# A change to a kernel

A Trainium2 kernel in raw Bass. Each change is traced through the code before it is run; then its result is given, and at the end why.

## The inputs

From the reference program:

~~~python
kernel_name = 'mk_flamingo_gated_d2_seqx_r8_63ba83'
~~~

The reference program's inputs, by name, type and shape:

~~~text
x: float32 [64, 64, 128]
ctx_1024: float32 [64, 64, 128]
g_xattn: float32 [2]
g_ffn: float32 [2]
L0_xattn_Wq: float32 [128, 128]
L0_xattn_bq: float32 [128]
L0_xattn_Wk: float32 [128, 128]
L0_xattn_bk: float32 [128]
L0_xattn_Wv: float32 [128, 128]
L0_xattn_bv: float32 [128]
L0_ffn_centroids: float32 [8, 128]
L0_ffn_ln_g: float32 [8, 128]
L0_ffn_ln_b: float32 [8, 128]
L0_ffn_w1: float32 [8, 512, 128]
L0_ffn_b1: float32 [8, 512]
L0_ffn_w2: float32 [8, 128, 512]
L0_ffn_b2: float32 [8, 128]
L1_xattn_Wq: float32 [128, 128]
L1_xattn_bq: float32 [128]
L1_xattn_Wk: float32 [128, 128]
L1_xattn_bk: float32 [128]
L1_xattn_Wv: float32 [128, 128]
L1_xattn_bv: float32 [128]
L1_ffn_wg_red: float32 [16, 128]
L1_ffn_wg: float32 [8, 16]
L1_ffn_w1: float32 [8, 128, 512]
L1_ffn_b1: float32 [8, 512]
L1_ffn_w2: float32 [8, 512, 128]
L1_ffn_b2: float32 [8, 128]
~~~

## The kernel

This version passes the check below. Parts that the changes do not touch are left out, as marked.

~~~python
from contextlib import ExitStack
import concourse.bass as bass
from concourse import mybir
F32 = mybir.dt.float32
BF16 = mybir.dt.bfloat16
I32 = mybir.dt.int32
ALU = mybir.AluOpType
ACT = mybir.ActivationFunctionType
X_AXIS = mybir.AxisListType.X
P = 128
# ... lines 11 to 17 stand in the diff
def build(nc, t, out):
    B, S, D = t["x"].shape
    E = t["L0_ffn_centroids"].shape[0]
    F = t["W2_0"].shape[1] // E
    R = t["L1_ffn_wg_red"].shape[0]
    TOK = B * S
    TILES = TOK // P
    GT = 4
    G = TILES // GT
    W = GT * D
    SEQ = W // S
    FC = F // P
    ST = TILES + E - 1
    SW = F + FC + 2
    KW = S + E
# ... lines 33 to 42 stand in the diff
    out_rows = out.rearrange("b s d -> (b s) d")
    sorted_rows = [nc.dram_tensor(f"sorted_rows{l}", [(DUMMY + 1) * P, RW], F32, kind="Internal").ap() for l in range(2)]
    x2_rows = nc.dram_tensor("x2_rows", [TOK, D], F32, kind="Internal").ap()
    with ExitStack() as ctx:
        def sb(name, shape, dt=F32):
            return ctx.enter_context(nc.sbuf_tensor(name, shape, dt))
        def sem(name):
            return ctx.enter_context(nc.semaphore(name))
        X = sb("X", [P, TILES, D])
        ROW = sb("ROW", [P, TILES, RW])
        ctxT = sb("ctxT", [P, TOK])
        W2 = [sb(f"W2_{l}", [P, E * F]) for l in range(2)]
# ... lines 55 to 67 stand in the diff
        ident = sb("ident", [P, P])
        before, ones_b = sb("before", [P, P], BF16), sb("ones_b", [P, P], BF16)
        ones = sb("ones", [P, P])
# ... lines 71 to 80 left out
        V0 = [sb(f"V0{i}", [P, GT, VW]) for i in range(2)]
        K1 = sb("K1", [P, G * SEQ, KW])
        V1 = sb("V1", [P, TILES, VW])
# ... lines 84 to 104 left out
        eid, blk = sb("eid", [1, ST], I32), sb("blk", [1, ST], I32)
# ... lines 106 to 112 left out
        bank = [ctx.enter_context(nc.psum_tensor(f"bank{i}", [P, 512], F32)) for i in range(6)]
        pO = ctx.enter_context(nc.psum_tensor("pO", [P, 2, 512], F32))
        pT, pS, pK, pV, pP = bank[0], bank[1], bank[2], bank[3:5], bank[5]
        pS3 = pS[:, 0:GT * KW].rearrange("p (j c) -> p j c", j=GT)
# ... lines 117 to 130 stand in the diff
        s_S, s_max, s_exp, s_PT, s_pTc, s_PV, s_x1 = (
# ... lines 132 to 137 stand in the diff
        s_dve = sem("s_dve")
        s_stage = [sem(f"s_stage{i}") for i in range(NS)]
        s_row = [sem(f"s_row{i}") for i in range(NR)]
        s_hat, s_rt, s_rtc, s_h, s_hTc, s_y, s_yb, s_out = (
            sem(n) for n in ("s_hat", "s_rt", "s_rtc", "s_h", "s_hTc", "s_y", "s_yb", "s_out"))
        s_done = [sem(f"s_done{i}") for i in range(NO)]
        N_CONST = 19
        block = ctx.enter_context(nc.Block())
        def n(l, g):
            return l * G + g + 1
        def nb_(l, b):
            return l * NB + b + 1
        def wait_group(eng, semaphore, l, g):
            if n(l, g) >= 1:
                eng.wait_ge(semaphore, n(l, g))
# ... lines 153 to 156 left out
        def batch_after(g):
            return next((b for b, (t0, t1) in enumerate(BATCHES) if t1 == (g + 1) * GT), None)
        def load_table(eng, table, s0, top_value):
            return nc.values_load_multi_w_load_instructions(
                table[0:1, s0:s0 + CHUNK], engines=[eng.engine], min_val=0, max_val=top_value,
                skip_runtime_bounds_check_because="the tile table is clamped by a min on the chip")[1]
        @block.sync
        def _(sp):
            def load_x(l, g):
                src = x_rows if l == 0 else x2_rows
                sp.dma_start(X[:, tiles_of(g), :], src[g * W:(g + 1) * W, :].rearrange("(j p) d -> p j d", p=P)
                             ).then_inc(s_x[g], 16)
# ... lines 169 to 182 stand in the diff
                             ).then_inc(s_w2[l], 16)
            sp.wait_ge(s_const, N_CONST)
            for l in range(2):
                sp.dma_start(sorted_rows[l][DUMMY * P:(DUMMY + 1) * P, :], pad_rows[:, :]).then_inc(s_dummy, 16)
            def fill_pads(l):
                sp.wait_ge(s_toti, l + 1)
# ... lines 189 to 191 left out
                for e in range(E):
                    sp.dma_start(sorted_rows[l][bass.ds(ends[e], P), :], pad_rows[:, :]).then_inc(s_fill, 16)
            def mlp(l):
                sp.wait_ge(s_eid, l + 1)
                experts, blocks = {}, {}
                def load_stage(s):
                    if s % CHUNK == 0:
                        for k, value in enumerate(load_table(sp, eid, s, E - 1)):
                            experts[s + k] = value
                    if l == 1 or s >= NS:
# ... lines 202 to 228 stand in the diff
                               else 16 * 2 * len(range(i, ST, NO)))
            fill_pads(0)
# ... lines 231 to 238 left out
        def _(pool):
            pool.memset(ident[:, :], 0.0).then_inc(s_ident, 1)
            pool.memset(minus_half[:, :, :], -0.5).then_inc(s_const, 1)
            pool.wait_ge(s_ident, 1)
            pool.affine_select(out=ident[:, :], in_=ident[:, :], compare_op=ALU.not_equal, fill=1.0, base=0,
                               pattern=[[-1, P]], channel_multiplier=1).then_inc(s_ident, 1)
            pool.memset(ones[:, :], 1.0).then_inc(s_const, 1)
            pool.memset(inv_d[:, :], 1.0 / D).then_inc(s_const, 1)
            pool.wait_ge(s_const, 3)
            def pow_a(l, g):
                pool.wait_ge(s_stA, n(l, g))
# ... lines 250 to 259 stand in the diff
            pow_a(0, 2)
            pool.memset(before[:, :], 1.0).then_inc(s_const, 1)
            pool.memset(ones_b[:, :], 1.0).then_inc(s_const, 1)
            pool.iota(iota_e[:, :], [[1, E]], base=-E, channel_multiplier=0,
                      allow_small_or_imprecise_dtypes=True).then_inc(s_const, 1)
            pool.iota(base[:, :, :], [[0, BMAX], [REGION, E]], base=0, channel_multiplier=0,
                      allow_small_or_imprecise_dtypes=True).then_inc(s_const, 1)
            pool.memset(oh[0][:, 0, :], 0.0).then_inc(s_const, 1)
            pool.memset(pad_rows[:, :], 0.0).then_inc(s_const, 1)
            pool.wait_ge(s_const, 13)
            pool.affine_select(out=before[:, :], in_=before[:, :], compare_op=ALU.is_gt, fill=0.0, base=0,
                               pattern=[[1, P]], channel_multiplier=-1).then_inc(s_const, 1)
            pool.memset(pad_rows[:, ID:ID + 1].bitcast(I32), EMPTY).then_inc(s_const, 1)
            pool.iota(ROW[:, :, ID:RW].bitcast(I32), [[P, TILES], [0, RW - ID]], base=0, channel_multiplier=1
                      ).then_inc(s_const, 1)
            pool.iota(to_count[:, :], [[-REGION * P, E]], base=P - 1, channel_multiplier=0,
                      allow_small_or_imprecise_dtypes=True).then_inc(s_const, 1)
# ... lines 277 to 282 stand in the diff
                if l == 0:
                    pool.tensor_tensor(rB[:, :, t0:t1], pinB[:, :, t0:t1], minus_half[:, :, 0:t1 - t0], ALU.pow
                                       ).then_inc(s_powB, 1)
# ... lines 286 to 310 stand in the diff
                                        bass.IndirectOffsetOnAxis(ap=rows[s % NR][:, ID:ID + 1].bitcast(I32), axis=0),
                                        ob[s % NO][:, :], None, bounds_check=TOK - 1, oob_is_err=False
                                        ).then_inc(s_done[s % NO], 16)
            for l in range(2):
                attention(l)
                for s in range(ST):
                    scatter_out(l, s)
# ... lines 318 to 341 stand in the diff
                    wait_group(act, s_S, 0, g - 2)
                    act.wait_ge(s_mtc, 1)
                    to = K0[g % 2][:, :, 0:S]
                else:
                    act.wait_ge(s_mtc, 2)
# ... lines 347 to 360 stand in the diff
                    act.wait_ge(s_powB, nb_(0, b))
                    act.copy(ROW[:, t0:t1, C0], rB[:, 1, t0:t1])
                    act.activation(ROW[:, t0:t1, C2], rB[:, 0, t0:t1], ACT.Identity, bias=ones[:, 0:1],
                                   scale=tanh_g[:, 2:3])
                    act.wait_ge(s_z, nb_(0, b))
                    act.activation(th[:, t0:t1], zz[:, t0:t1], ACT.Tanh, scale=0.5).then_inc(s_cact_th, 1)
                    act.wait_ge(s_cact_th, b + 1)
                    act.activation(ROW[:, t0:t1, C4], th[:, t0:t1], ACT.Identity, bias=half_g[:, 0:1],
                                   scale=half_g[:, 0:1]).then_inc(s_cact, 1)
                else:
                    act.wait_ge(s_z, nb_(1, b))
                    act.activation(ge[:, t0:t1, :], gd[:, t0:t1, :], ACT.Exp).then_inc(s_cact, 1)
# ... lines 373 to 378 stand in the diff
                        for j in range(GT):
                            tt = c * GT + j
                            ins = act.activation(xn[c % 2][:, j, :], X[:, tt, :], ACT.Identity,
# ... lines 382 to 388 stand in the diff
                        for j in range(GT):
                            tt = i * GT + j
                            act.activation(pr[i % 2][:, j, :], pS3[:, j, 0:S], ACT.Exp, bias=nmx[:, tt:tt + 1])
# ... lines 392 to 397 stand in the diff
                        if l == 0 and i < 2:
                            act.wait_ge(s_const, N_CONST)
                        pP3 = pP[0:S, :].rearrange("p (j c) -> p j c", j=GT)
                        for h in range(2):
# ... lines 402 to 428 stand in the diff
                    at = l * ST + s
                    act.wait_ge(s_h, at + 1)
                    if at >= 3:
                        act.wait_ge(s_y, at - 2)
                    for c in range(FC):
                        part = slice(c * P, (c + 1) * P)
                        ins = act.activation(hT[s % 3][:, part], pH[s % 3][:, part], func,
                                             bias=stage[s % NS][:, F + c:F + c + 1])
# ... lines 437 to 445 stand in the diff
        def _(dve):
            chain = [0]
# ... lines 448 to 451 left out
            def after(value):
                dve.wait_ge(s_dve, value)
# ... lines 454 to 460 stand in the diff
                                              ALU.mult, ALU.add))
                dve.tensor_scalar(wqp[l][:, :], wq, nb[:, l:l + 1], D ** -0.5 if l == 0 else 1.0,
                                  ALU.add, ALU.mult).then_inc(s_wqp, 1)
            def prep_center():
                dve.wait_ge(s_ident, 2)
                dve.tensor_scalar(center[:, :], ident[:, :], -1.0 / D, None, ALU.add).then_inc(s_center, 1)
            def gate_norm():
                dve.tensor_tensor(wsq[0:R, :], pack[1][0:R, GATE:GATE + E], pack[1][0:R, GATE:GATE + E], ALU.mult
                                  ).then_inc(s_wsq, 1)
                dve.wait_ge(s_nsq, 1)
                dve.tensor_scalar(nsq[:, :], pO[:, 1, 0:E], GATE_EPS ** 2, None, ALU.max).then_inc(s_nmax, 1)
            def gate_scale():
                dve.wait_ge(s_rn, 1)
# ... lines 474 to 480 stand in the diff
                        ins = dve.tensor_copy(K0[i][:, :, S:KW], gc[0][:, :].unsqueeze(1).to_broadcast([P, SEQ, E]))
# ... lines 482 to 487 stand in the diff
                    ins = dve.bn_stats(bnA[:, tt, :], X[:, tt, :])
                link(ins)
                for tt in range(g * GT, (g + 1) * GT):
                    ins = dve.bn_aggr(mvA[:, tt, :], bnA[:, tt, :])
                link(ins)
                dve.tensor_scalar(pinA[:, tiles_of(g)], mvA[:, tiles_of(g), 1], EPS, None, ALU.add).then_inc(s_stA, 1)
            def shift_a(l, g):
                part = tiles_of(g)
                dve.wait_ge(s_powA, n(l, g))
                dve.scalar_tensor_tensor(nmA[:, part], mvA[:, part, 0], -1.0, rA[:, part], ALU.mult, ALU.mult
                                         ).then_inc(s_nm, 1)
# ... lines 499 to 505 left out
            def route_pick(l, b):
                t0, t1 = BATCHES[b]
# ... lines 508 to 530 left out
            def route_slot(l, b):
                t0, t1 = BATCHES[b]
# ... lines 533 to 538 left out
            def route_columns(l, b):
                t0, t1 = BATCHES[b]
                k = t1 - t0
                sl = slice(t0, t1)
                te = [P, k, E]
                mean = mvB[:, sl, 0]
                root = mark(dve.tensor_tensor(rAi[:, sl], pinA[:, sl], rA[:, sl], ALU.mult))
                dve.wait_ge(s_powB, nb_(l, b))
                if l == 0:
                    ready = mark(dve.tensor_tensor(zt[:, sl], top[:, sl], rB[:, 0, sl], ALU.mult))
                    dve.tensor_tensor(ROW[:, sl, C1], mean, rB[:, 1, sl], ALU.mult)
                    after(ready)
                    dve.tensor_tensor(zz[:, sl], zt[:, sl], rAi[:, sl], ALU.mult).then_inc(s_z, 1)
                    dve.scalar_tensor_tensor(ROW[:, sl, C3], mean, tanh_g[:, 2:3], rB[:, 0, sl], ALU.mult, ALU.mult
                                             ).then_inc(s_cols, 1)
                else:
                    ready = mark(dve.tensor_tensor(gd[:, sl, :], lg[:, sl, :], top[:, sl].unsqueeze(2).to_broadcast(te),
                                                   ALU.subtract))
                    after(root)
                    link(dve.tensor_tensor(zt[:, sl], rAi[:, sl], ROW[:, sl, C0], ALU.mult))
                    after(ready)
                    dve.tensor_tensor(gd[:, sl, :], gd[:, sl, :], zt[:, sl].unsqueeze(2).to_broadcast(te), ALU.mult
                                      ).then_inc(s_z, 1)
                    dve.tensor_tensor(ROW[:, sl, C1], mean, ROW[:, sl, C0], ALU.mult)
            def route_score(l, b):
                t0, t1 = BATCHES[b]
# ... lines 565 to 569 left out
            def residual(l, i):
# ... lines 571 to 577 left out
                for j in range(GT):
                    tt = i * GT + j
# ... lines 580 to 582 left out
            def tile_table(l):
# ... lines 584 to 596 left out
                link(dve.tensor_tensor(jump[:, :, :], past[:, :, :], skip[:, :].unsqueeze(1).to_broadcast(te), ALU.mult))
                link(dve.reduce_sum(blk_f[:, :], jump[:, :, :], X_AXIS))
# ... lines 599 to 640 stand in the diff
            def mlp(l):
                dve.wait_ge(s_w2[l], 32)
                experts = {}
                def make_hat(s):
                    at = l * ST + s
                    r = rows[s % NR]
                    dve.wait_ge(s_row[s % NR], 16 * uses(l, s, NR))
                    if at >= 3:
                        dve.wait_ge(s_rt, at - 2)
                    dve.tensor_scalar(hat[s % 3][:, :], r[:, 0:D], r[:, C0:C0 + 1], r[:, C1:C1 + 1],
                                      ALU.mult, ALU.subtract).then_inc(s_hat, 1)
                def make_rT(s):
                    at = l * ST + s
# ... lines 654 to 664 left out
                def make_out(s):
                    at = l * ST + s
# ... lines 667 to 694 left out
        def _(pe):
            def prep_mt(l):
                pe.wait_ge(s_wqp, l + 1)
                if l == 1:
                    pe.wait_ge(s_mtc, 1)
# ... lines 700 to 717 stand in the diff
                pe.matmul(pO[:, 1, E:2 * E], pack[1][0:R, EXTRA:EXTRA + D], pack[1][0:R, GATE:GATE + E],
                          start=True, stop=True).then_inc(s_nsq, 1)
            def project_k(l, g):
                if l == 0:
                    pe.wait_ge(s_ctx[g], 16)
                pe.wait_ge(s_mtc, l + 1)
                wait_group(pe, s_kc, l, g - 1)
# ... lines 725 to 739 stand in the diff
                wait_group(pe, s_xTc, l, g - 1)
                for j in range(GT):
                    ins = pe.transpose(pT[:, j * P:(j + 1) * P], xn[g % 2][:, j, :], ident[:, :])
                ins.then_inc(s_T, 1)
            def scores(l, g):
                pe.wait_ge(s_xTc, n(l, g))
# ... lines 746 to 752 stand in the diff
                wait_group(pe, s_exp, l, g - 1)
                done = [b for b, (_, t1) in enumerate(BATCHES) if t1 <= (g - 1) * GT]
                if done or l == 1:
                    pe.wait_ge(s_slot, nb_(l, done[-1]) if done else NB)
                if l == 1 and g == 0:
                    pe.wait_ge(s_eid, 1)
                for j in range(GT):
                    for h in range(2):
                        at = j * P + h * S
                        q = 2 * j + h
                        keys = K0[g % 2][:, q, :] if l == 0 else K1[:, g * SEQ + q, :]
                        ins = pe.matmul(pS[h * S:(h + 1) * S, j * KW:(j + 1) * KW], xnT[g % 2][:, at:at + S], keys,
                                        start=True, stop=True)
                ins.then_inc(s_S, 1)
            def turn_probs(l, g):
                pe.wait_ge(s_exp, n(l, g))
                wait_group(pe, s_pTc, l, g - 1)
                if (l, g) == (0, 0):
                    pe.wait_ge(s_mtc, 2)
                for j in range(GT):
                    ins = pe.transpose(pP[0:S, j * P:(j + 1) * P], pr[g % 2][:, j, :], ident[:, :])
                ins.then_inc(s_PT, 1)
            def weigh_values(l, g):
                pe.wait_ge(s_pTc, n(l, g))
                pe.wait_ge(s_vc, g + 1 if l == 0 else 2 * G)
# ... lines 778 to 783 stand in the diff
                                    start=True, stop=True)
                ins.then_inc(s_PV, 1)
            def ranks(l, b):
                t0, t1 = BATCHES[b]
                k = t1 - t0
                pe.wait_ge(s_oh, nb_(l, b))
                wait_group(pe, s_exp, l, min(t1 // GT, G - 1))
                if l * (NB - 1) + b >= 1:
                    pe.wait_ge(s_acc, l * (NB - 1) + b)
# ... lines 793 to 804 left out
                if b == NB - 1:
                    tot = pT[:, 0:E]
                    pe.wait_ge(s_xTc, n(l, G - 1))
                    pe.matmul(tot, ones_b[:, :], base[:, 0, :], start=True, stop=False)
# ... lines 809 to 853 stand in the diff
                    pe.wait_ge(s_hat, at + 1)
                    if at >= 2:
                        pe.wait_ge(s_rtc, at - 1)
                    pe.transpose(pX[s % 2][:, 0:P], hat[s % 3][:, :], ident[:, :]).then_inc(s_rt, 1)
                def first_product(s):
                    at = l * ST + s
                    pe.wait_ge(s_rtc, at + 1)
                    pe.wait_ge(s_stage[s % NS], 16 * uses(l, s, NS))
# ... lines 862 to 867 left out
                def second_product(s):
                    at = l * ST + s
# ... lines 870 to 879 left out
                for i in range(-3, ST):
# ... lines 881 to 883 left out
                        first_product(i + 2)
# ... lines 885 to 893 stand in the diff
        "L0_xattn_Wq", "L0_xattn_bq", "L0_xattn_Wk", "L0_xattn_bk", "L0_xattn_Wv", "L0_xattn_bv",
# ... lines 895 to 898 left out
def _laid_out(inputs):
    import numpy as _np
    a = {name: _np.asarray(inputs[name]) for name in _INS}
# ... lines 902 to 908 stand in the diff
            pack[:, at:at + d] = a[f"L{l}_xattn_W{m}"]
# ... lines 910 to 915 stand in the diff
        else:
# ... lines 917 to 936 left out
    for name, laid in _laid_out(inputs).items():
# ... lines 938 to 944 left out
~~~

## The check

Each version is built for the chip and then run in the instruction-level simulator with its race detector on. The run must end, and the outputs must be finite and agree with the reference within bounds. A version can fail by a data race, a semaphore race, a deadlock, NaN or inf, wrong values, a read of memory that it has not written, or a refusal by the build. The simulator fills memory that was never written with NaN and refuses most reads of bytes that still belong to an earlier tile.

## Change 1, to the kernel above

~~~diff
--- before.py
+++ after.py
@@ -11,7 +11,7 @@
 EPS = 1e-5
 GATE_EPS = 1e-4
 EMPTY = 8192
-WQ, WK, WV, WVT, BQ, BK, BV, BVROW, GATE, EXTRA = 0, 128, 256, 384, 512, 513, 514, 515, 643, 651
+WQ, WK, BQ, BK, GAINS, WV, WVT, BV, BVROW, GATE, EXTRA = 0, 128, 256, 257, 258, 262, 390, 518, 519, 647, 655
 PACK = EXTRA + P
 C0, C1, C2, C3, C4, ID = range(P, P + 6)
 RW = P + 8
@@ -33,10 +33,10 @@
     VW = D + E + 1
     REGION = TILES + 1
     DUMMY = E * REGION
-    BATCHES = [(0, 8), (8, 16), (16, 24), (24, 28), (28, 32)]
+    BATCHES = [(0, 8), (8, 16), (16, 20), (20, 24), (24, 28), (28, 32)]
     NB = len(BATCHES)
     BMAX = 8
-    NS, NR, NO = 6, 8, 4
+    NS, NR, NO = 6, 12, 4
     CHUNK = 13
     assert D == P and S * 2 == P and GT * TILES == P and ST % CHUNK == 0
     x_rows = t["x"].rearrange("b s d -> (b s) d")
@@ -55,13 +55,13 @@
         B2 = [sb(f"B2_{l}", [P, E * D]) for l in range(2)]
         stage = [sb(f"stage{i}", [P, SW]) for i in range(NS)]
         pack = [sb(f"pack{l}", [P, PACK]) for l in range(2)]
-        graw, tanh_g, half_g = sb("graw", [P, 4]), sb("tanh_g", [P, 4]), sb("half_g", [P, 1])
+        tanh_g, half_g = sb("tanh_g", [P, 4]), sb("half_g", [P, 1])
         wsum, nb = sb("wsum", [P, 2]), sb("nb", [P, 2])
         wqp = [sb(f"wqp{l}", [P, D]) for l in range(2)]
         MT = [sb(f"MT{l}", [P, D]) for l in range(2)]
         kb = sb("kb", [P, 2])
         WvX = [sb(f"WvX{l}", [P, D + E]) for l in range(2)]
-        bvx = [sb(f"bvx{l}", [1, 2 * (D + E)]) for l in range(2)]
+        biasx = [sb(f"biasx{l}", [P, D + E]) for l in range(2)]
         center = sb("center", [P, P])
         gc = [sb(f"gc{l}", [P, E]) for l in range(2)]
         wsq, nsq, rn, gt = sb("wsq", [P, E]), sb("nsq", [P, E]), sb("rn", [P, E]), sb("gt", [P, E])
@@ -117,14 +117,13 @@
         pR0 = 320
         pX, pH = (bank[0], bank[5]), bank[2:5]
         s_pack = [sem(f"s_pack{l}") for l in range(2)]
-        s_g = sem("s_g")
         s_x = [sem(f"s_xin{g}") for g in range(G)]
         s_ctx = [sem(f"s_ctxin{g}") for g in range(G)]
         s_w2 = [sem(f"s_w2{l}") for l in range(2)]
         s_const, s_ident = sem("s_const"), sem("s_ident")
         s_dummy = sem("s_dummy")
-        s_tanh, s_center, s_wqp, s_mt, s_mtc, s_gc, s_gcc, s_wvg, s_wvx, s_kgate = (
-            sem(n) for n in ("s_tanh", "s_center", "s_wqp", "s_mt", "s_mtc", "s_gc", "s_gcc", "s_wvg", "s_wvx", "s_kgate"))
+        s_tanh, s_center, s_wqp, s_mt, s_mtc, s_gc, s_gcc, s_wvg, s_wvx, s_biasx, s_kgate = (
+            sem(n) for n in ("s_tanh", "s_center", "s_wqp", "s_mt", "s_mtc", "s_gc", "s_gcc", "s_wvg", "s_wvx", "s_biasx", "s_kgate"))
         s_wsq, s_nsq, s_nmax, s_rn, s_gt = (sem(n) for n in ("s_wsq", "s_nsq", "s_nmax", "s_rn", "s_gt"))
         s_stA, s_powA, s_nm, s_xn, s_T, s_xTc = (sem(n) for n in ("s_stA", "s_powA", "s_nm", "s_xn", "s_T", "s_xTc"))
         s_K, s_kc, s_V, s_vc = (sem(n) for n in ("s_K", "s_kc", "s_V", "s_vc"))
@@ -132,6 +131,7 @@
             sem(n) for n in ("s_S", "s_max", "s_exp", "s_PT", "s_pTc", "s_PV", "s_x1"))
         s_pinB, s_powB, s_oh, s_rank, s_slot, s_z, s_cact, s_cols = (
             sem(n) for n in ("s_pinB", "s_powB", "s_oh", "s_rank", "s_slot", "s_z", "s_cact", "s_cols"))
+        s_pack0b = sem("s_pack0b")
         s_cact_th, s_acc = sem("s_cact_th"), sem("s_acc")
         s_sc = [sem(f"s_sc{i}") for i in range(4)]
         s_tot, s_toti, s_eid, s_fill = sem("s_tot"), sem("s_toti"), sem("s_eid"), sem("s_fill")
@@ -169,14 +169,13 @@
             def load_ctx(g):
                 sp.dma_start(ctxT[:, g * W:(g + 1) * W], t["ctxT"][:, g * W:(g + 1) * W]).then_inc(s_ctx[g], 16)
             load_x(0, 0)
+            load_ctx(0)
             load_x(0, 1)
-            load_ctx(0)
+            load_ctx(1)
             sp.dma_start(pack[1][:, :], t["pack1"]).then_inc(s_pack[1], 16)
-            load_x(0, 2)
-            for g in range(1, G):
+            for g in range(2, G):
+                load_x(0, g)
                 load_ctx(g)
-                if g + 2 < G:
-                    load_x(0, g + 2)
             for l in range(2):
                 sp.dma_start(W2[l][:, :], t[f"W2_{l}"]).then_inc(s_w2[l], 16)
                 sp.dma_start(B2[l][:, :], t[f"L{l}_ffn_b2"].rearrange("e d -> (e d)").partition_broadcast(P)
@@ -202,27 +201,30 @@
                         sp.wait_ge(s_hTc, l * ST + s - NS + 1)
                     sp.dma_start(stage[s % NS][:, :], t[f"EX_{l}"][bass.ds(experts[s] * P, P), :]
                                  ).then_inc(s_stage[s % NS], 16)
+                def load_blocks(s):
+                    for k, value in enumerate(load_table(sp, blk, s, DUMMY)):
+                        blocks[s + k] = value
                 def load_rows(s):
-                    if s % CHUNK == 0:
-                        for k, value in enumerate(load_table(sp, blk, s, DUMMY)):
-                            blocks[s + k] = value
+                    if s % CHUNK == 0 and s:
+                        load_blocks(s)
                     if s >= NR:
                         sp.wait_ge(s_done[(s - NR) % NO], 16 * uses(l, s - NR, NO))
                     sp.dma_start(rows[s % NR][:, :], sorted_rows[l][bass.ds(blocks[s] * P, P), :]
                                  ).then_inc(s_row[s % NR], 16)
                 for s in range(NS):
                     load_stage(s)
+                load_blocks(0)
                 for i in range(4):
                     sp.wait_ge(s_sc[i], 16 * (l + 1) * TILES // 4)
                 sp.wait_ge(s_fill, 16 * E * (l + 1))
                 sp.wait_ge(s_dummy, 32)
                 for s in range(NR):
                     load_rows(s)
-                for s in range(NS, ST + 2):
+                for s in range(NS, ST + 3):
                     if s < ST:
                         load_stage(s)
-                    if NR <= s + 2 < ST:
-                        load_rows(s + 2)
+                    if NR <= s + 3 < ST:
+                        load_rows(s + 3)
             def all_done(l):
                 for i in range(NO):
                     sp.wait_ge(s_done[i], 16 * (l + 1) * len(range(i, ST, NO)) if l == 0
@@ -250,10 +252,10 @@
                 part = tiles_of(g)
                 pool.tensor_tensor(rA[:, part], pinA[:, part], minus_half[:, 0, 0:GT], ALU.pow).then_inc(s_powA, 1)
             pow_a(0, 0)
+            pow_a(0, 1)
             pool.memset(prT[0][:, :, :], 0.0).then_inc(s_const, 1)
             for i in range(2):
                 pool.memset(V0[i][:, :, VW - 1:VW], 1.0).then_inc(s_const, 1)
-            pow_a(0, 1)
             pool.wait_ge(s_nmax, 1)
             pool.tensor_tensor(rn[:, :], nsq[:, :], minus_half[:, 0, 0:E], ALU.pow).then_inc(s_rn, 1)
             pool.memset(prT[1][:, :, :], 0.0).then_inc(s_const, 1)
@@ -277,6 +279,8 @@
             pool.iota(iota_s[:, :], [[1, ST]], base=0, channel_multiplier=0,
                       allow_small_or_imprecise_dtypes=True).then_inc(s_const, 1)
             pool.memset(V1[:, :, VW - 1:VW], 1.0).then_inc(s_const, 1)
+            for g in range(3, G):
+                pow_a(0, g)
             def pow_b(l, b):
                 t0, t1 = BATCHES[b]
                 pool.wait_ge(s_pinB, nb_(l, b))
@@ -286,25 +290,30 @@
                 else:
                     pool.tensor_tensor(ROW[:, t0:t1, C0], pinB[:, 0, t0:t1], minus_half[:, 0, 0:t1 - t0], ALU.pow
                                        ).then_inc(s_powB, 1)
-            def scatter_rows(l, b):
+            def scatter_rows(l, b, half):
                 t0, t1 = BATCHES[b]
+                if half * GT >= t1 - t0:
+                    return
                 pool.wait_ge(s_slot, nb_(l, b))
                 pool.wait_ge(s_cols, nb_(l, b))
                 if l == 0:
                     pool.wait_ge(s_cact, nb_(l, b))
-                for tt in range(t0, t1):
+                for tt in range(t0 + half * GT, t0 + half * GT + GT):
                     pool.indirect_dma_start(sorted_rows[l], bass.IndirectOffsetOnAxis(ap=slot[:, tt:tt + 1], axis=0),
                                             ROW[:, tt, :], None, bounds_check=DUMMY * P - 1, oob_is_err=False
                                             ).then_inc(s_sc[tt % 4], 16)
             def attention(l):
                 for i in range(-3, G + 1):
                     b = batch_after(i - 1)
+                    late = batch_after(i - 2)
                     if b is not None:
                         pow_b(l, b)
-                    if i + 3 < G and (l, i) not in ((0, -3), (0, -2), (0, -1)):
+                    if l == 1 and i + 3 < G:
                         pow_a(l, i + 3)
+                    if late is not None:
+                        scatter_rows(l, late, 1)
                     if b is not None:
-                        scatter_rows(l, b)
+                        scatter_rows(l, b, 0)
             def scatter_out(l, s):
                 pool.wait_ge(s_out, l * ST + s + 1)
                 pool.indirect_dma_start((x2_rows, out_rows)[l],
@@ -318,24 +327,21 @@
         @block.scalar
         def _(act):
             act.dma_start(pack[0][:, 0:WV], t["pack0"][:, 0:WV]).then_inc(s_pack[0], 16)
-            act.dma_start(pack[0][:, WV:PACK], t["pack0"][:, WV:PACK]).then_inc(s_pack[0], 16)
-            act.dma_start(graw[:, :], t["g"]).then_inc(s_g, 16)
-            act.wait_ge(s_g, 16)
-            act.activation(tanh_g[:, :], graw[:, :], ACT.Tanh).then_inc(s_tanh, 1)
-            def prep(l):
+            act.dma_start(pack[0][:, WV:PACK], t["pack0"][:, WV:PACK]).then_inc(s_pack0b, 16)
+            act.wait_ge(s_pack[0], 16)
+            act.activation(tanh_g[:, :], pack[0][:, GAINS:GAINS + 4], ACT.Tanh).then_inc(s_tanh, 1)
+            def prep_key(l):
                 act.wait_ge(s_mt, l + 1)
                 act.copy(MT[l][:, :], pP[:, 0:D])
                 act.copy(kb[:, l:l + 1], pP[:, D:D + 1]).then_inc(s_mtc, 1)
-                act.wait_ge(s_wvg, l + 1)
+            def prep_value(l):
                 act.wait_ge(s_tanh, 1)
-                tg, tg0 = tanh_g[:, l:l + 1], tanh_g[0:1, l:l + 1]
-                act.activation(WvX[l][:, 0:D], pack[l][:, WVT:WVT + D], ACT.Copy, scale=tg)
-                act.activation(WvX[l][:, D:D + E], pO[:, 0, 0:E], ACT.Copy, scale=tg)
-                for k in range(2):
-                    at = k * (D + E)
-                    act.activation(bvx[l][0:1, at:at + D], pack[l][0:1, BVROW:BVROW + D], ACT.Copy, scale=tg0)
-                    ins = act.activation(bvx[l][0:1, at + D:at + D + E], pO[0:1, 0, E:2 * E], ACT.Copy, scale=tg0)
-                ins.then_inc(s_wvx, 1)
+                if l == 0:
+                    act.wait_ge(s_pack0b, 16)
+                else:
+                    act.wait_ge(s_pack[1], 16)
+                act.activation(WvX[l][:, 0:D], pack[l][:, WVT:WVT + D], ACT.Copy, scale=tanh_g[:, l:l + 1]
+                               ).then_inc(s_wvx, 1)
             def evict_k(l, g):
                 act.wait_ge(s_K, n(l, g))
                 if l == 0:
@@ -347,14 +353,6 @@
                     to = K1[:, g * SEQ:(g + 1) * SEQ, 0:S]
                 act.activation(to, pK[:, :].rearrange("p (q s) -> p q s", q=SEQ), ACT.Identity,
                                bias=kb[:, l:l + 1]).then_inc(s_kc, 1)
-            def evict_v(l, g):
-                act.wait_ge(s_V, n(l, g))
-                if l == 0:
-                    wait_group(act, s_PV, 0, g - 2)
-                for h in range(2):
-                    to = V0[g % 2][:, 2 * h:2 * h + 2, 0:D + E] if l == 0 else V1[:, g * GT + 2 * h:g * GT + 2 * h + 2, 0:D + E]
-                    ins = act.copy(to, pV[h][:, 0:2 * (D + E)].rearrange("p (j c) -> p j c", j=2))
-                ins.then_inc(s_vc, 1)
             def columns(l, b):
                 t0, t1 = BATCHES[b]
                 if l == 0:
@@ -373,6 +371,8 @@
             def attention(l):
                 for i in range(-1, G + 1):
                     c = i + 1
+                    if (l, i) == (0, -1):
+                        prep_key(0)
                     if c < G:
                         act.wait_ge(s_nm, n(l, c))
                         wait_group(act, s_T, l, c - 2)
@@ -382,7 +382,7 @@
                                                  bias=nmA[:, tt:tt + 1], scale=rA[:, tt:tt + 1])
                         ins.then_inc(s_xn, 1)
                     if (l, i) == (0, -1):
-                        prep(0)
+                        prep_value(0)
                     if 0 <= i < G:
                         act.wait_ge(s_max, n(l, i))
                         wait_group(act, s_PT, l, i - 2)
@@ -392,6 +392,8 @@
                         act.copy(xg[:, tiles_of(i), :], pS3[:, :, S:KW]).then_inc(s_exp, 1)
                     if c < G and l == 0:
                         evict_k(0, c)
+                    if (l, i) == (0, 0):
+                        prep_value(1)
                     if 0 <= i < G:
                         act.wait_ge(s_PT, n(l, i))
                         wait_group(act, s_PV, l, i - 2)
@@ -402,27 +404,23 @@
                             part = slice(h * S, (h + 1) * S)
                             ins = act.copy(prT[i % 2][part, :, part], pP3[:, :, part])
                         ins.then_inc(s_pTc, 1)
-                    if c < G and l == 0:
-                        evict_v(0, c)
                     if c < G:
                         act.wait_ge(s_T, n(l, c))
                         wait_group(act, s_S, l, c - 2)
                         act.wait_ge(s_const, 3)
                         act.activation(xnT[c % 2][:, :], pT[:, :], ACT.Identity, bias=inv_d[:, 0:1]).then_inc(s_xTc, 1)
                     if (l, i) == (0, -1):
-                        prep(1)
+                        prep_key(1)
                         act.activation(half_g[:, :], tanh_g[:, 2:3], ACT.Copy, scale=0.5)
                     if l == 0 and i == G:
-                        for g in range(2):
+                        for g in range(3):
                             evict_k(1, g)
-                            evict_v(1, g)
                     b = batch_after(i - 1)
                     if b is not None:
                         columns(l, b)
                     if l == 0 and i == G:
-                        for g in range(2, G // 2):
+                        for g in range(3, G):
                             evict_k(1, g)
-                            evict_v(1, g)
             def mlp(l):
                 func = ACT.Relu if l == 0 else ACT.Gelu
                 for s in range(ST):
@@ -437,9 +435,6 @@
                     ins.then_inc(s_hTc, 1)
             attention(0)
             mlp(0)
-            for g in range(G // 2, G):
-                evict_k(1, g)
-                evict_v(1, g)
             attention(1)
             mlp(1)
         @block.vector
@@ -454,7 +449,7 @@
             def link(ins):
                 after(mark(ins))
             def prep_query(l):
-                dve.wait_ge(s_pack[l], 32 if l == 0 else 16)
+                dve.wait_ge(s_pack[l], 16)
                 wq = pack[l][:, WQ:WQ + D]
                 link(dve.reduce_sum(wsum[:, l:l + 1], wq, X_AXIS))
                 link(dve.scalar_tensor_tensor(nb[:, l:l + 1], wsum[:, l:l + 1], -1.0 / D, pack[l][:, BQ:BQ + 1],
@@ -474,7 +469,7 @@
                 dve.tensor_tensor(gt[:, :], pO[:, 1, E:2 * E], rn[:, :], ALU.mult).then_inc(s_gt, 1)
             def gate_columns(l):
                 dve.wait_ge(s_gc, l + 1)
-                dve.tensor_copy(gc[l][:, :], pS[:, 0:E]).then_inc(s_gcc, 1)
+                dve.tensor_copy(gc[l][:, :], pS[:, 0:E] if l == 0 else pO[:, 1, 16:16 + E]).then_inc(s_gcc, 1)
                 dve.wait_ge(s_gcc, l + 1)
                 if l == 0:
                     for i in range(2):
@@ -482,6 +477,23 @@
                 else:
                     ins = dve.tensor_copy(K1[:, :, S:KW], gc[1][:, :].unsqueeze(1).to_broadcast([P, G * SEQ, E]))
                 ins.then_inc(s_kgate, 1)
+            def value_bias(l):
+                dve.wait_ge(s_tanh, 1)
+                dve.wait_ge(s_wvg, l + 1)
+                tg = tanh_g[:, l:l + 1]
+                dve.tensor_scalar(WvX[l][:, D:D + E], pO[:, l, 0:E], tg, None, ALU.mult)
+                dve.tensor_scalar(biasx[l][:, 0:D], pack[l][:, BVROW:BVROW + D], tg, None, ALU.mult)
+                dve.tensor_scalar(biasx[l][:, D:D + E], pO[:, l, 32:32 + E], tg, None, ALU.mult).then_inc(s_biasx, 1)
+            def evict_v(l, g):
+                dve.wait_ge(s_V, n(l, g))
+                dve.wait_ge(s_biasx, l + 1)
+                if l == 0:
+                    wait_group(dve, s_PV, 0, g - 2)
+                for h in range(2):
+                    to = V0[g % 2][:, 2 * h:2 * h + 2, 0:D + E] if l == 0 else V1[:, g * GT + 2 * h:g * GT + 2 * h + 2, 0:D + E]
+                    ins = dve.tensor_tensor(to, pV[h][:, 0:2 * (D + E)].rearrange("p (j c) -> p j c", j=2),
+                                            biasx[l][:, :].unsqueeze(1).to_broadcast([P, 2, D + E]), ALU.add)
+                ins.then_inc(s_vc, 1)
             def stats_a(l, g):
                 dve.wait_ge(s_x[g], 16 * (l + 1))
                 for tt in range(g * GT, (g + 1) * GT):
@@ -599,42 +611,59 @@
                 link(dve.tensor_tensor(blk_f[:, :], blk_f[:, :], iota_s[0:1, :], ALU.add))
                 dve.tensor_scalar(eid[:, :], eid_f[:, :], float(E - 1), None, ALU.min)
                 dve.tensor_scalar(blk[:, :], blk_f[:, :], float(DUMMY), None, ALU.min).then_inc(s_eid, 1)
+            def first_groups():
+                prep_center()
+                stats_a(0, 0)
+                prep_query(0)
+                shift_a(0, 0)
+                stats_a(0, 1)
+                gate_columns(0)
+                value_bias(0)
+                shift_a(0, 1)
+                evict_v(0, 0)
+                prep_query(1)
+                gate_norm()
+                stats_a(0, 2)
+                gate_scale()
+                stats_a(0, 3)
+                stats_a(0, 4)
             def attention(l):
-                if l == 1:
+                if l == 0:
+                    first_groups()
+                else:
                     for i in range(4):
                         dve.wait_ge(s_sc[i], 16 * TILES // 4)
-                for i in range(-3, G + 1):
-                    if 0 <= i < G:
+                    for g in range(G):
+                        if g >= G - 3:
+                            stats_a(1, g - (G - 3))
+                        evict_v(1, g)
+                    shift_a(1, 0)
+                for i in range(G + 1):
+                    if i < G:
                         dve.wait_ge(s_S, n(l, i))
                         dve.reduce_max(nmx[:, tiles_of(i)], pS3[:, :, 0:S], X_AXIS, negate=True).then_inc(s_max, 1)
                     b = batch_after(i - 1)
-                    if 0 <= i - 1 < G:
+                    if i >= 1:
                         dve.wait_ge(s_x1, n(l, i - 1))
                         ready = stats_b(l, i - 1)
                         if b is not None:
                             after(ready)
                             route_pick(l, b)
-                    if i + 3 < G:
-                        stats_a(l, i + 3)
-                    if (l, i) == (0, -3):
-                        prep_query(0)
-                        prep_center()
-                    if (l, i) == (0, -2):
-                        gate_columns(0)
-                    if (l, i) == (0, -1):
-                        prep_query(1)
-                        gate_norm()
-                    if 0 <= i + 2 < G:
-                        shift_a(l, i + 2)
-                    if (l, i) == (0, -1):
-                        gate_scale()
+                    if (l, i) == (0, 0):
                         gate_columns(1)
+                        value_bias(1)
+                    if l == 0 and i + 1 < G:
+                        evict_v(0, i + 1)
                     if b is not None:
                         route_slot(l, b)
+                        route_columns(l, b)
                         if b == NB - 1:
                             tile_table(l)
-                        route_columns(l, b)
-                    if 0 <= i < G:
+                    if i + (5, 3)[l] < G:
+                        stats_a(l, i + (5, 3)[l])
+                    if i + 2 < G:
+                        shift_a(l, i + 2)
+                    if i < G:
                         residual(l, i)
                     if b is not None and l == 1:
                         route_score(l, b)
@@ -700,18 +729,18 @@
                 pe.matmul(pP[:, 0:D], pack[l][:, WK:WK + D], wqp[l][:, :], start=True, stop=True)
                 pe.matmul(pP[:, D:D + 1], wqp[l][:, :], pack[l][:, BK:BK + 1], start=True, stop=True).then_inc(s_mt, 1)
             def prep_gate(l):
-                gates = pack[0][:, GATE:GATE + E] if l == 0 else gt[:, :]
                 if l == 0:
                     pe.wait_ge(s_center, 1)
+                    pe.wait_ge(s_pack0b, 16)
+                    pe.matmul(pS[:, 0:E], center[:, :], pack[0][:, GATE:GATE + E], start=True, stop=True).then_inc(s_gc, 1)
                 else:
                     pe.wait_ge(s_gt, 1)
-                pe.matmul(pS[:, 0:E], center[:, :], gates, start=True, stop=True).then_inc(s_gc, 1)
+                    pe.matmul(pO[:, 1, 16:16 + E], center[:, :], gt[:, :], start=True, stop=True).then_inc(s_gc, 1)
+            def prep_value(l):
                 pe.wait_ge(s_gcc, l + 1)
-                if l == 1:
-                    pe.wait_ge(s_wvx, 1)
-                pe.matmul(pO[:, 0, 0:E], pack[l][:, WV:WV + D], gc[l][:, :], start=True, stop=True)
-                pe.matmul(pO[0:1, 0, E:2 * E], pack[l][:, BV:BV + 1], gc[l][:, :], start=True, stop=True
-                          ).then_inc(s_wvg, 1)
+                pe.matmul(pO[:, l, 0:E], pack[l][:, WV:WV + D], gc[l][:, :], start=True, stop=True)
+                pe.matmul(pO[:, l, 32:32 + E], pack[l][:, BV:BV + 1].to_broadcast([P, P]), gc[l][:, :],
+                          start=True, stop=True).then_inc(s_wvg, 1)
             def gate_norm():
                 pe.wait_ge(s_wsq, 1)
                 pe.matmul(pO[:, 1, 0:E], ones[0:R, :], wsq[0:R, :], start=True, stop=True)
@@ -725,15 +754,14 @@
                 pe.matmul(pK[:, :], MT[l][:, :], ctxT[:, g * W:(g + 1) * W], start=True, stop=True).then_inc(s_K, 1)
             def project_v(l, g):
                 pe.wait_ge(s_wvx, l + 1)
-                pe.wait_ge(s_const, 3)
+                pe.wait_ge(s_biasx, l + 1)
                 wait_group(pe, s_vc, l, g - 1)
                 vw = D + E
                 for h in range(2):
-                    pe.matmul(pV[h][:, 0:2 * vw], ones[0:1, :], bvx[l][0:1, :], start=True, stop=False)
                     for j in range(2):
                         at = g * W + (2 * h + j) * P
                         ins = pe.matmul(pV[h][:, j * vw:(j + 1) * vw], ctxT[:, at:at + P], WvX[l][:, :],
-                                        start=False, stop=j == 1)
+                                        start=True, stop=True)
                 ins.then_inc(s_V, 1)
             def turn_queries(l, g):
                 pe.wait_ge(s_xn, n(l, g))
@@ -746,7 +774,7 @@
                 if l == 0:
                     pe.wait_ge(s_kc, g + 1)
                     pe.wait_ge(s_kgate, 1)
-                    pe.wait_ge(s_gcc, 2)
+                    pe.wait_ge(s_gcc, 1)
                 else:
                     pe.wait_ge(s_kc, 2 * G)
                     pe.wait_ge(s_kgate, 2)
@@ -778,6 +806,7 @@
                 wait_group(pe, s_x1, l, g - 1)
                 if (l, g) == (0, 0):
                     pe.wait_ge(s_wvx, 2)
+                    pe.wait_ge(s_biasx, 2)
                 for j in range(GT):
                     v = V0[g % 2][:, j, :] if l == 0 else V1[:, g * GT + j, :]
                     ins = pe.matmul(pO[:, j // 2, (j % 2) * VW:(j % 2 + 1) * VW], prT[g % 2][:, j, :], v,
@@ -809,45 +838,63 @@
                     for s in range(k + 1):
                         ins = pe.matmul(tot, ones_b[:, :], oh[b][:, s, :], start=False, stop=s == k)
                     ins.then_inc(s_tot, 1)
+            def keep_warm(count, l, g):
+                wait_group(pe, s_x1, l, g)
+                for k in range(count):
+                    pe.matmul(pO[:, k % 2, :], ident[:, :], ctxT[:, 0:W], start=True, stop=True)
             def attention(l):
-                for i in range(-1, G + 1):
-                    c = i + 1
-                    if (l, i) == (0, -1):
-                        pe.wait_ge(s_ident, 2)
-                        pe.wait_ge(s_pack[0], 32)
-                        prep_mt(0)
-                        prep_gate(0)
-                    if 0 <= i < G:
-                        scores(l, i)
-                    if c < G and l == 0:
-                        project_k(0, c)
-                        project_v(0, c)
-                    if 0 <= i < G:
-                        turn_probs(l, i)
-                    if c < G:
-                        turn_queries(l, c)
-                    if (l, i) == (0, -1):
-                        prep_mt(1)
-                        gate_norm()
+                if l == 0:
+                    pe.wait_ge(s_ident, 2)
+                    for k in range(10):
+                        pe.matmul(pO[:, 0, 0:P], ident[:, :], ident[:, :], start=True, stop=True)
+                    pe.wait_ge(s_pack[0], 16)
+                    prep_mt(0)
+                    prep_gate(0)
+                    project_k(0, 0)
+                    prep_value(0)
+                    project_v(0, 0)
+                    turn_queries(0, 0)
+                    prep_mt(1)
+                    gate_norm()
+                else:
+                    project_ahead_v()
+                    turn_queries(1, 0)
+                for i in range(G):
+                    scores(l, i)
+                    if i + 1 < G and l == 0:
+                        project_k(0, i + 1)
+                        project_v(0, i + 1)
+                    if (l, i) == (0, 0):
                         prep_gate(1)
-                    if l == 0 and i == G:
-                        project_k(1, 0)
-                        project_v(1, 0)
+                        prep_value(1)
+                    elif l == 1 or i == G - 1:
+                        keep_warm(2, l, i - 1)
+                    elif i > 1:
+                        keep_warm(1, l, i - 1)
+                    turn_probs(l, i)
+                    if i + 1 < G:
+                        turn_queries(l, i + 1)
                     b = batch_after(i - 1)
                     if b is not None:
                         ranks(l, b)
-                    if 0 <= i < G:
-                        weigh_values(l, i)
-            def project_ahead(groups):
-                for g in groups:
-                    project_k(1, g)
+                    weigh_values(l, i)
+                if l == 0:
+                    for g in range(3):
+                        project_k(1, g)
+                ranks(l, NB - 1)
+                if l == 0:
+                    for g in range(3, G):
+                        project_k(1, g)
+                keep_warm(3, l, G - 1)
+            def project_ahead_v():
+                for g in range(G):
                     project_v(1, g)
             def mlp(l):
                 pe.wait_ge(s_w2[l], 32)
                 pe.wait_ge(s_eid, l + 1)
                 if l == 0:
-                    pe.wait_ge(s_kc, G + G // 2)
-                    pe.wait_ge(s_vc, G + G // 2)
+                    pe.wait_ge(s_kc, 2 * G)
+                    pe.wait_ge(s_vc, G)
                 experts = {}
                 def turn_rows(s):
                     at = l * ST + s
@@ -885,9 +932,7 @@
                     if 0 <= i:
                         second_product(i)
             attention(0)
-            project_ahead(range(1, G // 2))
             mlp(0)
-            project_ahead(range(G // 2, G))
             attention(1)
             mlp(1)
 _INS = ["x", "ctx_1024", "g_xattn", "g_ffn",
@@ -902,7 +947,6 @@
     tokens, d = a["x"].shape[0] * a["x"].shape[1], a["x"].shape[2]
     laid = {name: a[name] for name in _AS_GIVEN}
     laid["ctxT"] = a["ctx_1024"].reshape(tokens, d).T
-    laid["g"] = _np.broadcast_to(_np.concatenate([a["g_xattn"], a["g_ffn"]])[None, :], (P, 4))
     for l in range(2):
         pack = _np.zeros((P, PACK), _np.float32)
         for at, m in ((WQ, "q"), (WK, "k"), (WV, "v")):
@@ -910,6 +954,7 @@
         pack[:, WVT:WVT + d] = a[f"L{l}_xattn_Wv"].T
         for at, m in ((BQ, "q"), (BK, "k"), (BV, "v")):
             pack[:, at] = a[f"L{l}_xattn_b{m}"]
+        pack[:, GAINS:GAINS + 4] = _np.concatenate([a["g_xattn"], a["g_ffn"]])[None, :]
         pack[:, BVROW:BVROW + d] = a[f"L{l}_xattn_bv"][None, :]
         if l == 0:
             pack[:, GATE:GATE + a["L0_ffn_centroids"].shape[0]] = a["L0_ffn_centroids"].T
~~~

### Trace

1. Hunks in order.
 - Constants: `pack` is re-laid out (GAINS 258..261, WV 262). BATCHES grows to six, so NB = 6, and NR = 12.
 - SBUF: `graw` and `bvx` go, and `biasx` comes.
 - Semaphores: `s_g` goes; `s_biasx` and `s_pack0b` come.
 - SP: the load order changes, `load_blocks(0)` moves earlier, and the row lookahead becomes 3.
 - Pool: `pow_a(0, 1)` moves earlier, `pow_a(0, g)` for g in 3..7 moves into the preamble, and `scatter_rows` is split into halves.
 - - ACT: `prep` splits into `prep_key` and `prep_value`, `evict_v` leaves, and all `evict_k(1, g)` run at the end of `attention(0)`.
 - DVE: gains `value_bias`, `evict_v` and `first_groups`, and a new loop order with `stats_a(l, i + (5, 3)[l])` late in the trip.
 - PE: warm-up matmuls into `pO`, gates of layer 1 in `pO[:, 1, 16:24]`, value bias without the ones matmul, and a new loop order.
 - Host: the gains go into `pack`.

2. Sizes. The assertion `GT * TILES == P` with GT = 4 gives TILES = 32 and G = 8. W = 512, S = 64, SEQ = 8. E comes from the centroids. `n(0, g)` is g + 1 and `nb_(0, b)` is b + 1.

3. Pack offsets. WQ 0..127, WK 128..255, BQ 256, BK 257, GAINS 258..261, WV 262..389, WVT 390..517, BV 518, BVROW 519..646, GATE 647, EXTRA 655. No two overlap with E = 8. The first ACT DMA writes 0:262, so it covers what `prep_query(0)`, `prep_mt(0)` and the Tanh read after `s_pack[0]` reaches 16. The second half is waited for by PE in `prep_gate(0)` and by ACT in `prep_value(0)`. DVE `value_bias(0)` reads BVROW with only `s_wvg`, but PE raises `s_wvg` after its own wait on `s_pack0b`, so the bytes have landed.

4. Does the start of the kernel get through? DVE: center, `stats_a(0, 0)` (s_stA 1), `prep_query(0)` (s_wqp 1), `shift_a(0, 0)` after Pool's s_powA 1, `stats_a(0, 1)` (s_stA 2), then `gate_columns(0)` after PE's s_gc 1. `value_bias(0)` needs s_wvg 1, which PE `prep_value(0)` gives after s_gcc 1. `shift_a(0, 1)` needs s_powA 2, and Pool issues that second. `evict_v(0, 0)` needs s_V 1; PE `project_v(0, 0)` needs s_wvx 1 (ACT, after the xn activations that need s_nm 1) and s_biasx 1. All of these are met.

5. The gate exchange. DVE `prep_query(1)` gives s_wqp 2 and `gate_norm` gives s_wsq. PE answers with s_nsq and DVE gives s_nmax. Pool passes `pool.wait_ge(s_nmax, 1)` and gives s_rn. DVE `stats_a(0, 2)` raises s_stA to 3, `gate_scale` passes, and `stats_a(0, 3)` and `stats_a(0, 4)` raise s_stA to 5. Pool's `pow_a(0, 2)` needs 3 and is met.

6. The PSUM sharing of `pO`. `project_v(0, 0)` waits for s_biasx 1, so DVE has read bank 0 of `pO` before PE goes on. In bank 1, PE `prep_gate(1)` waits for s_gt, `prep_value(1)` waits for s_gcc 2, and `weigh_values(0, 0)` waits for s_biasx 2. Each DVE read is finished before the next PE write. `keep_warm` waits for s_x1 of the preceding group, and the following products use `start=True`. Its width of 512 fp32 is one bank, the limit the Trainium skill gives under its PSUM page.

7. Pool's preamble. Does any wait there depend on something Pool does only later? The added lines are `for g in range(3, G): pow_a(0, g)`, placed after the V1 memset and ahead of `attention(0)`. Each trip runs `pool.wait_ge(s_stA, n(l, g))`:
 - g = 3 needs 4, already there.
 - g = 4 needs 5, already there.
 - g = 5 needs 6.
 - g = 6 needs 7.
 - g = 7 needs 8.
 Only DVE's `stats_a` raises s_stA in the printed code.

8. DVE loop, layer 0.
 - Trip i = 0: reduce_max, `gate_columns(1)`, `value_bias(1)`, `evict_v(0, 1)`, `stats_a(0, 5)` (s_stA 6), `shift_a(0, 2)` with s_powA 3, `residual(0, 0)`.
 - Trip i = 1: `batch_after(0)` looks for t1 = 4, which is no batch. `evict_v(0, 2)`, `stats_a(0, 6)` (s_stA 7), `shift_a(0, 3)` with s_powA 4, `residual(0, 1)`.
 - Pool has now done `pow_a` for g = 3..6 and waits for s_stA 8.

9. Trip i = 2. `batch_after(1)` looks for t1 = 8 and gives b = 0. After `stats_b(0, 1)` and `route_pick(0, 0)`, and `evict_v(0, 3)`, the code runs `route_slot(l, b)` and then `route_columns(l, b)`. Inside the latter stands `dve.wait_ge(s_powB, nb_(l, b))`, that is s_powB at least 1, on no condition. `stats_a(l, i + (5, 3)[l])`, here `stats_a(0, 7)`, comes after it in the same trip. So s_stA is 7 while DVE waits.

10. Who raises s_powB? Only `pow_b`, on Pool, called from `attention(l)`, first as `pow_b(0, 0)` in its trip i = 2. Pool reaches `attention(0)` only after `pow_a(0, 7)`, which waits for s_stA 8. DVE's `stats_a(0, 7)` sits behind the wait for s_powB 1. Each queue issues in its own program order, so neither wait can be met. Might the last trips of range(3, G) be fewer? G is 8, and `stats_a(0, 7)` has no earlier call: `first_groups` stops at group 4, and trips 0 and 1 give 5 and 6. The cycle is closed. In the code before, DVE ran `stats_a(l, i + 3)` ahead of `route_columns`, and Pool ran `pow_b` ahead of its `pow_a(l, i + 3)`.

11. Remaining places. PE stops later, at a product that needs the third residual, and ACT stops in `columns(0, 0)` on s_powB. `scatter_rows` in halves covers tiles 0..3 and 4..7 of the two long batches and four tiles of each short one, so the count of 8 per `s_sc` holds. The end of `project_ahead_v` against DVE's `evict_v(1, g)` alternates properly.

12. Weighing. The startup chain, the pack layout and the shared `pO` banks close. The Pool and DVE cycle, s_stA 8 against s_powB 1, is met on every schedule, in trip i = 2 of layer 0, before any output is written. The forecast is a deadlock.

Verdict before the run: it deadlocks (chance of passing: 3 in 100).

### Result

The version deadlocked.

~~~text
DeadlockException: Deadlock detected!
simulate(): machine quiescent with 27 timeline(s) still parked — deadlock:
  core 0 I-1809: parked on SemWait { wait: SyncWait { sync_type: semaphore, id: 139, ant_name: Some("s_stA"), wait_mode: sem_ge_imm, wait_value: Some(8), wait_reg: None }, receive_overhead_ns: 35 }
  core 0 I-2495: parked on SemWait { wait: SyncWait { sync_type: semaphore, id: 157, ant_name: Some("s_powB"), wait_mode: sem_ge_imm, wait_value: Some(1), wait_reg: None }, receive_overhead_ns: 8 }
  core 0 I-3533: parked on SemWait { wait: SyncWait { sync_type: semaphore, id: 157, ant_name: Some("s_powB"), wait_mode: sem_ge_imm, wait_value: Some(1), wait_reg: None }, receive_overhead_ns: 7 }
[cut]
~~~

## Trying a fix

Steps 7 to 10 found this: `s_stA` waiting for 8 is Pool's preamble `pow_a(0, 7)`; `s_powB` waiting for 1 is DVE's `route_columns(0, 0)` and ACT's `columns(0, 0)`. A repair can issue `stats_a(0, 7)` before that DVE wait. The printed message is cut.

~~~diff
--- before.py
+++ after.py
@@ -655,4 +655,6 @@
                     if l == 0 and i + 1 < G:
                         evict_v(0, i + 1)
+                    if i + (5, 3)[l] < G:
+                        stats_a(l, i + (5, 3)[l])
                     if b is not None:
                         route_slot(l, b)
@@ -660,6 +662,4 @@
                         if b == NB - 1:
                             tile_table(l)
-                    if i + (5, 3)[l] < G:
-                        stats_a(l, i + (5, 3)[l])
                     if i + 2 < G:
                         shift_a(l, i + 2)
~~~

In trip 2 `stats_a(0, 7)` needs only the load of group 7, so `s_stA` reaches 8, Pool leaves its preamble and `pow_b(0, 0)` raises `s_powB`. The old code also ran `stats_a` between `route_pick` and `route_slot`, and it touches later tiles. Counts and space are unchanged. The risk is a race or a size in left-out code that the deadlock hid, since six batches, 12 row buffers and the second layer never ran. Chance of passing: 84 in 100.

The patched version deadlocked.

~~~text
DeadlockException: Deadlock detected!
simulate(): machine quiescent with 10 timeline(s) still parked — deadlock:
  Core 0: PE waits for ACT, ACT waits for DVE, DVE waits for PE.
  Core 0: PE is stuck at I-8245 (EventSemaphore, just before kernel.py:801): s_exp (Sem151) is 10 and must be >= 11. ACT I-2966 (TensorCopy, kernel.py:392) would add 1, but comes 10 instructions after I-2955, where ACT is stuck; 5 more instructions would add to it.
  Core 0: ACT is stuck at I-2955 (EventSemaphore, just before kernel.py:381): s_nm (Sem141) is 11 and must be >= 12. DVE I-4862 (TensorScalarPtr, kernel.py:509) would add 1, but comes 8 instructions after I-4849, where DVE is stuck; 3 more instructions would add to it.
[cut]
~~~

### A second try, on top of the first

The first fault is gone: layer 0 completes, and a second fault that it hid shows in layer 1. ACT, in trip 2, waits for `s_nm` 12, that is `n(1, 3)`, and has 11: eight from layer 0 and three from `shift_a(1, 0)`, `shift_a(1, 2)` and `shift_a(1, 3)`. The change's loop starts at 0 and calls `shift_a(l, i + 2)`; `first_groups` supplies groups 0 and 1 in layer 0, but layer 1 has only `shift_a(1, 0)`, so group 1 is skipped. The twelfth increment is then `shift_a(1, 4)` in DVE's trip 2, likely behind the rank wait in `route_slot(1, 0)`. PE stands in `turn_probs(1, 2)` on `s_exp` 11, ahead of `ranks(1, 0)`. The message is cut before DVE's line. A repair can supply the missing call before the loop, where `stats_a(1, 1)` has already run.

~~~diff
--- before.py
+++ after.py
@@ -639,4 +639,5 @@
                         evict_v(1, g)
                     shift_a(1, 0)
+                    shift_a(1, 1)
                 for i in range(G + 1):
                     if i < G:
~~~

With `shift_a(1, 1)`, `s_nm` is 10 before the loop and 12 after trip 1, so ACT passes in trip 2, and `nmA` of group 1 gets its own layer's value. The call needs `s_powA` 10, which Pool's `pow_a(1, 1)` gives from `stats_a(1, 1)`. The other prologues cover every group: `stats_a` 0 to 2 and then 3 to 7. What remains is the unrun second half of layer 1, where a race could still show. Chance of passing: 88 in 100.

The patched version passed the check.

The run confirms both mends in the simulator; the version was not run on a chip. They cure the two cycles without loosening a wait. Given up is the late place of `stats_a`, in layer 1 as well, where the first deadlock did not call for it; no run tested that part alone. The second try's "likely" for the wait in `route_slot(1, 0)` guesses at left-out lines.

## Why change 1 failed

The rules come from the code. Pool's preamble may wait only for statistics that DVE issues before its first wait on work behind that preamble. A loop that starts later needs its prologue to name every group skipped, in each layer. Before the change, DVE's loop started at -3 and `shift_a(l, i + 2)` covered groups 0 and 1 in both layers.

A chip would hang too: the Trainium skill's page on debugging hangs lists an unsatisfiable set of semaphore waits as a cause, and the first cycle is unsatisfiable on every schedule.

The trace in hindsight. The forecast was right, and by the real cause. Steps 7 to 10 decided it, and they hold.

The trace was incomplete: step 8 follows layer 0 only, and step 11 closes layer 1 on `evict_v` alone. Neither lists the groups that `shift_a` covers in layer 1, so the second deadlock came out only once the first was mended.

Step 3's E = 8 is the first size of `L0_ffn_centroids`, and EXTRA minus GATE is 8. Step 8 names `residual`, whose body is partly left out. The first result settled only the first deadlock. The pass of the patched version bears out the closures on `pO` sharing and on the scatter counts, in the simulator.

To carry over. When per-group work is hoisted out of one engine's loop into its preamble, compare the last count it waits for with what the producing engine can reach before it needs anything behind that preamble. When a loop's start is trimmed, list the group indices that its calls still cover in each layer.
